# A change to a kernel

A Trainium2 kernel in raw Bass. Each change is traced through the code before it is run; then its result is given, and at the end why.

## The inputs

The reference program's inputs, by name, type and shape:

~~~text
L0_attn_x: float32 [32, 256, 128]
L0_attn_conv_w: float32 [4, 1, 128]
L0_attn_conv_b: float32 [128]
L0_attn_Wp: float32 [128, 128]
L0_attn_bp: float32 [128]
L0_attn_Ws: float32 [128, 64]
L0_attn_bs: float32 [64]
L0_attn_A_log: float32 [64]
L0_attn_dt_log: float32 [64]
L0_attn_Wo: float32 [64, 128]
L0_attn_bo: float32 [128]
L0_ffn_Wr: float32 [128, 64]
L0_ffn_br: float32 [64]
L0_ffn_Wup: float32 [64, 128, 32]
L0_ffn_bup: float32 [64, 32]
L0_ffn_Wgate: float32 [64, 128, 32]
L0_ffn_bgate: float32 [64, 32]
L0_ffn_Wdown: float32 [64, 32, 128]
L0_ffn_bdown: float32 [64, 128]
L0_c: float32 [32, 128]
L0_wmod: float32 [128, 768]
~~~

## The kernel

This version passes the check below. Parts that the changes do not touch are left out, as marked.

~~~python
from contextlib import ExitStack
import concourse.bass as bass
from concourse import mybir
F32 = mybir.dt.float32
F16 = mybir.dt.float16
I32 = mybir.dt.int32
ALU = mybir.AluOpType
ACT = mybir.ActivationFunctionType
AX = mybir.AxisListType
P = 128
CONSTS = ["ident", "ones", "same_half", "before", "from_half0", "shift_up", "pair_sum", "rank"]
CLAMP = 30.0
W_SCALE = 32.0
FS_SCALE = 4096.0
class Chain:
    def __init__(self, eng, sem, start=0):
        self.eng, self.sem, self.n = eng, sem, start
    def add(self, ins):
        ins.then_inc(self.sem, 1)
        self.n = self.n + 1
    def then_wait(self, ins):
        self.add(ins)
        self.eng.wait_ge(self.sem, self.n)
def wait_pairs(eng, sem, n):
    if not isinstance(n, int) or n > 0:
        eng.wait_ge(sem, n)
def adaln_kernel(nc, x, Wp, Ws, Wo, Wr, br, Wup, Wgate, Wdown, bdown, c, wmod, params, consts, sel_const, out):
    B, L, D = x.shape
    N = Ws.shape[1]
    E = Wr.shape[1]
    H = Wup.shape[1] // E
    TAPS = params.shape[1] - 6 - 2 * (E * H // P)
    PAIRS = B // 2
    PT = 2 * L
    TILES = PT // P
    HALF = PAIRS * L
    CH = E * H // P
# ... lines 38 to 43 left out
    BUDGET = (B * L // G) * 16
    NG = HALF // G
# ... lines 46 to 48 left out
    with ExitStack() as ctx:
        def sb(name, shape, dt=F32):
            return ctx.enter_context(nc.sbuf_tensor(name, shape, dt))
        def sem(name):
            return ctx.enter_context(nc.semaphore(name))
        bank = [ctx.enter_context(nc.psum_tensor(f"bank{k}", [P, 512], F32)) for k in range(8)]
        xres = sb("xres", [P, PAIRS * PT])
        scores = sb("scores", [P, HALF])
        h2_hi = sb("h2_hi", [P, PAIRS * PT], F16)
        h2_lo = sb("h2_lo", [P, PAIRS * PT], F16)
        cst = sb("cst", [P, 7 * P + NG + 12])
        sel = sb("sel", [P, CH * P], F16)
# ... lines 61 to 63 left out
        mod = sb("mod", [P, 6, B])
        ga_bo = sb("ga_bo", [P, B])
        sort_a, sort_b, sort_c = sb("sort_a", [P, HALF]), sb("sort_b", [P, HALF]), sb("sort_c", [P, HALF])
        wtap = sb("wtap", [P, TAPS, 2 * N])
        wp_sb, ws_sb = sb("wp_sb", [P, 2 * N]), sb("ws_sb", [P, N])
        wo_a, wo_b = sb("wo_a", [P, D]), sb("wo_b", [P, D])
        wr_sb = sb("wr_sb", [P, E])
        bd_a, bd_b = sb("bd_a", [P, D]), sb("bd_b", [P, D])
        br_row = sb("br_row", [P, E])
        par = sb("par", [P, TAPS + 6 + 2 * CH])
        conv_sb, cols = par[:, 0:TAPS], par[:, TAPS:TAPS + 3]
        ssm_in = par[:, TAPS + 3:TAPS + 6]
        bup_c, bgate_c = par[:, TAPS + 6:TAPS + 6 + CH], par[:, TAPS + 6 + CH:TAPS + 6 + 2 * CH]
        ssm = sb("ssm", [P, 24])
        c_sb, cs_sb, cT = sb("c_sb", [B, D]), sb("cs_sb", [B, D]), sb("cT", [P, B])
        tmp6 = sb("tmp6", [P, 3, 2 * B])
        bias_p = sb("bias_p", [P, 2])
        decay_row = sb("decay_row", [P, L])
# ... lines 82 to 84 left out
        s1_buf = [sort_c[:, 6 * D + k * PT:6 * D + (k + 1) * PT] for k in range(6)]
        xn1, xn2 = (v.rearrange("p (t d) -> p t d", d=D) for v in s1_buf[0:2])
# ... lines 87 to 94 left out
        lg, lgm, exl, sc = (sb(n, [P, TILES, E]) for n in ("lg", "lgm", "exl", "sc"))
# ... lines 96 to 98 left out
        ge = sort_c[:, 0:7 * NG].rearrange("p (d q) -> p d q", d=7)
# ... lines 100 to 103 left out
        oT = sort_c[:, 0:PT]
# ... lines 105 to 110 left out
        fs2 = sort_c[:, 4 * PT:5 * PT].bitcast(F16)
        fsn, eq, cum, kept = (sort_c[:, PT + k * L:PT + (k + 1) * L] for k in range(4))
        den, rden = sb("den", [P, TILES]), sb("rden", [P, 2 * TILES])
        fs_h1 = sort_c[:, 5 * PT:5 * PT + L // 2].bitcast(F16)
        def const(name):
            k = CONSTS.index(name)
            return cst[:, k * P:(k + 1) * P] if name != "rank" else cst[:, k * P:k * P + NG]
        eps_c = cst[:, 7 * P + NG:7 * P + NG + 1]
        one_c = cst[:, 7 * P + NG + 1:7 * P + NG + 2]
        expscale_c = cst[:, 7 * P + NG + 2:7 * P + NG + 3]
        topdigit_c = cst[:, 7 * P + NG + 3:7 * P + NG + 10]
        half_eps_c, newton_c = (cst[:, 7 * P + NG + 10 + k:7 * P + NG + 11 + k] for k in range(2))
        ident = const("ident")
        params_in, w_in, br_in, x_in, x_half = (sem(n) for n in ("params_in", "w_in", "br_in", "x_in", "x_half"))
        c_silu, cT_done, cT_copied, mod_done = (sem(n) for n in ("c_silu", "cT_done", "cT_copied", "mod_done"))
        biasp_done, setup_step, prep_done, ssm_step, ssm_done = (
            sem(n) for n in ("biasp_done", "setup_step", "prep_done", "ssm_step", "ssm_done"))
        zeroed, wsplit_step, wsplit_done = sem("zeroed"), sem("wsplit_step"), sem("wsplit_done")
        mv_ready, rs_step, rs_ready = ([sem(f"{n}{k}") for k in (1, 2)] for n in ("mv_ready", "rs_step", "rs_ready"))
        stat_step, norm_step, xn_ready = ([sem(f"{n}{k}") for k in (1, 2)] for n in ("stat_step", "norm_step", "xn_ready"))
        tr1_done, h_ready, proj_done, clamped, gate_step, gates_ready, psum_taken = (
            sem(n) for n in ("tr1_done", "h_ready", "proj_done", "clamped", "gate_step", "gates_ready", "psum_taken"))
        scan_step, y_ready, wo_done, att_ready, tr2_done, resid_done = (
            sem(n) for n in ("scan_step", "y_ready", "wo_done", "att_ready", "tr2_done", "resid_done"))
        tr3_done, h2_ready, split_step, split_done, router_done = (
# ... lines 136 to 143 stand in the diff
        den_done, den_step, fsn_ready, fs_hi_ready, fs2_ready = (
# ... lines 145 to 150 stand in the diff
        up_done, gate_done, fsb_done, silu_done, weighted, hi_ready, lo_ready, down_done = (
            sem(n) for n in ("up_done", "gate_done", "fsb_done", "silu_done", "weighted", "hi_ready",
                             "lo_ready", "down_done"))
        out_done, o_ready, tr5_done, fin_ready, stored = (
            sem(n) for n in ("out_done", "o_ready", "tr5_done", "fin_ready", "stored"))
        x_view = x.rearrange("(h j) (s p) d -> j h p s d", h=2, p=P)
# ... lines 157 to 163 stand in the diff
            v = t[:].rearrange("p (n a j) -> p n a j", a=2, j=j)
            return v[:, :, 0, :], v[:, :, 1, :]
        def within(t, k, first, end, j):
            v = t[:].rearrange("p (n k) -> p n k", k=k)[:, :, first:end].rearrange("p n (m a j) -> p n m a j", a=2, j=j)
            return v[:, :, :, 0, :], v[:, :, :, 1, :]
        log = HALF.bit_length() - 1
        STEPS = log * (log + 1) // 2
        sorted_in, merged_in = bufs[(STEPS - 1) % 2], bufs[STEPS % 2]
        DEEPEST = 7
        def run_pairs(eng, stages):
# ... lines 174 to 183 left out
        def run_experts(eng, experts):
            experts(0, 0, first=True)
# ... lines 186 to 195 left out
        def wait_slot_split(eng, i, k, first):
            if k >= RING:
                wait_low(eng, i, k - RING)
            elif not first:
                wait_low(eng, i - 1, k - RING + CH)
        def low_part(eng, ops, i, k, done):
            eng.wait_ge(hi_ready, i * CH + k + 1)
            wait_pairs(eng, down_done, i * CH + k + 1 - RING)
            ops.tensor_tensor(act_lo[:, k % RING, :], act[:, k % RING, :], act_hi[:, k % RING, :],
                              ALU.subtract).then_inc(done, 1)
# ... lines 206 to 226 stand in the diff
                                     x_view[bass.ds(i, 1), h].rearrange("a p s d -> (a p) s d")).then_inc(x_in, 16)
            load_pair(0)
            with sp_eng.Fori(1, PAIRS) as i:
                sp_eng.wait_ge(x_in, 32 * i)
                load_pair(i)
            def spill(i):
                for q in range(CH // GROUP):
                    sp_eng.wait_ge(gated_up, i * CH + (q + 1) * GROUP)
                    sp_eng.dma_start(h_dram[bass.ds(i, 1), q].rearrange("a p n -> (a p) n"),
# ... lines 236 to 246 stand in the diff
                sp_eng.wait_ge(spilled[q], 16 * PAIRS * CH // GROUP // SLOTS)
            def load_h(i, slot):
# ... lines 249 to 255 stand in the diff
                for q in range(CH // GROUP):
                    slot = par * (CH // GROUP) + q
                    sp_eng.wait_ge(weighted, (i - 2) * CH + (q + 1) * GROUP)
                    load_h(i, slot)
            with sp_eng.Fori(1, PAIRS // 2) as j:
                refill(2 * j, 0)
                refill(2 * j + 1, 1)
        t1_ps, proj_ps, u_ps, o_ps, t2_ps, t3_ps, lg_ps, t4_ps = bank
        @block.gpsimd
        def _(pool):
            zeros = Chain(pool, zeroed)
            for t in (wo_a[N:P, :], wo_b[0:N, :], bd_a[E:P, :], bd_b[0:E, :], hT[:]):
                zeros.then_wait(nc.gpsimd.memset(t, 0.0))
            raw = [(sort_a[:, 0:2048], up_hi, up_lo), (sort_a[:, 2048:4096], gate_hi, gate_lo),
                   (sort_b[:, 0:2048], down_hi, down_lo)]
            def split_weights(i):
                if not isinstance(i, int) or i >= WEIGHT_PIECES:
                    return
                w, hi, lo = raw[i * len(raw) // WEIGHT_PIECES]
                width = CH * P * len(raw) // WEIGHT_PIECES
# ... lines 276 to 282 stand in the diff
                nc.gpsimd.tensor_tensor(lo, w, hi, ALU.subtract).then_inc(wsplit_done, 1)
            def newton(i, which):
                r = rstd[:, which]
                pool.wait_ge(rs_ready[which], i + 1)
                steps = Chain(pool, norm_step[which], i * 3)
                steps.then_wait(nc.gpsimd.tensor_tensor(r[:, 2, :], r[:, 1, :], r[:, 1, :], ALU.mult))
                steps.then_wait(nc.gpsimd.tensor_tensor(r[:, 2, :], r[:, 3, :], r[:, 2, :], ALU.mult))
                steps.then_wait(nc.gpsimd.tensor_tensor(r[:, 2, :], r[:, 2, :], newton_c.to_broadcast([P, TILES]), ALU.add))
                nc.gpsimd.tensor_tensor(r[:, 4, :], r[:, 1, :], r[:, 2, :], ALU.mult).then_inc(rstd_ready[which], 1)
            def scan_input(i):
# ... lines 293 to 295 left out
                nc.gpsimd.tensor_tensor(bu[:], spo[:], pair_cols(ub, i % 2, L), ALU.mult).then_inc(bu_ready, 1)
            def split(i):
# ... lines 298 to 300 left out
                nc.gpsimd.tensor_tensor(pair_cols(h2_lo, i), h2[:], pair_cols(h2_hi, i),
                                        ALU.subtract).then_inc(split_done, 1)
            run_pairs(pool, ((lambda i: newton(i, 0), 1), (scan_input, 3), (lambda i: newton(i, 1), 5), (split, 6), (split_weights, 0)))
            def gate_up(i):
                for k in range(CH):
# ... lines 306 to 309 left out
                    nc.gpsimd.tensor_tensor(h, h, silu_up[:, k % 4, :], ALU.mult).then_inc(gated_up, 1)
            gate_up(0)
            with pool.Fori(1, PAIRS) as i:
                gate_up(i)
            def experts(i, par, first=False, last=False):
                for k in range(CH):
                    if k not in SPLIT_BY_DVE:
                        low_part(pool, nc.gpsimd, i, k, lo_ready)
            run_experts(pool, experts)
        @block.vector
# ... lines 320 to 356 stand in the diff
            def stats(i, which):
                v = pair_cols(xres, i).rearrange("p (t d) -> p t d", d=D)
                steps = Chain(dve, stat_step[which], i * TILES)
                V.memset(tick[:, 0:1], 0.0)
                for t in range(TILES):
                    steps.add(V.bn_stats(stat[:, which, t, :], v[:, t, :]))
                dve.wait_ge(stat_step[which], steps.n)
                V.memset(tick[:, 1:2], 0.0)
                for t in range(TILES):
                    last = V.bn_aggr(mv[:, which, t, :], stat[:, which, t, :])
# ... lines 367 to 370 left out
            def norm(i, which, xn, xn_read):
                v = pair_cols(xres, i).rearrange("p (t d) -> p t d", d=D)
# ... lines 373 to 375 left out
                for t in range(TILES):
                    last = V.tensor_scalar(xn[:, t, :], v[:, t, :], mv[:, which, t, 0:1], r[:, 4, t:t + 1],
                                           ALU.subtract, ALU.mult)
                last.then_inc(xn_ready[which], 1)
            def clamp(i):
                dve.wait_ge(proj_done, i + 1)
                wait_pairs(dve, gate_step, 2 * i - 1)
                V.tensor_scalar(tcl[:], proj_ps[:], bias_p[:, 0:1], CLAMP, ALU.add, ALU.min).then_inc(clamped, 1)
            def scan(i):
                dve.wait_ge(gates_ready, i + 1)
                V.tensor_scalar(cd[:], qd[:], -2.0, 1.0, ALU.mult, ALU.add).then_inc(scan_step, 1)
                dve.wait_ge(bu_ready, i + 1)
                V.tensor_tensor_scan(state[:], decay_row[:], bu[:], 0.0, ALU.mult, ALU.add).then_inc(scan_step, 1)
                dve.wait_ge(scan_step, 2 * i + 2)
                wait_pairs(dve, wo_done, i)
                V.tensor_tensor(y[:], cd[:], state[:], ALU.mult).then_inc(y_ready, 1)
# ... lines 392 to 396 left out
            def softmax_shift(i):
                dve.wait_ge(router_done, i + 1)
                steps = Chain(dve, sm_step, i * 4)
                steps.then_wait(V.tensor_tensor(lg[:], lg_ps[:, 0:TILES * E].rearrange("p (t e) -> p t e", e=E),
                                                br_row[:].unsqueeze(1).to_broadcast([P, TILES, E]), ALU.add))
                steps.then_wait(V.tensor_reduce(smx[:, 0, :], lg[:], AX.X, ALU.max))
                V.tensor_tensor(lgm[:], lg[:], smx[:, 0, :].unsqueeze(2).to_broadcast([P, TILES, E]),
                                ALU.subtract).then_inc(shifted, 1)
            def softmax_scale(i):
# ... lines 406 to 410 left out
                V.tensor_tensor(sc[:], exl[:], smx[:, 2, :].unsqueeze(2).to_broadcast([P, TILES, E]),
                                ALU.mult).then_inc(sc_ready, 1)
# ... lines 413 to 415 left out
            order = Chain(dve, sort_step)
            def exchange(pair_of, src, dst, *where):
                a, b = pair_of(src, *where)
                oa, ob = pair_of(dst, *where)
                order.add(V.tensor_tensor(oa, a, b, ALU.max))
                order.add(V.tensor_tensor(ob, a, b, ALU.min))
                dve.wait_ge(sort_step, order.n)
            def exchange_split(src, dst, k, j):
                a0, b0 = within(dst, k, j, 3 * j, j)[0], within(src, k, j, 3 * j, j)[1]
                a1, b1 = within(src, k, k - 3 * j, k - j, j)[0], within(dst, k, k - 3 * j, k - j, j)[1]
                order.add(V.tensor_tensor(within(dst, k, j, 3 * j, j)[1], a0, b0, ALU.min))
                order.add(V.tensor_tensor(within(dst, k, k - 3 * j, k - j, j)[0], a1, b1, ALU.max))
                outer = order.n
                a, b = within(src, k, 3 * j, k - 3 * j, j)
                oa, ob = within(dst, k, 3 * j, k - 3 * j, j)
                order.add(V.tensor_tensor(oa, a, b, ALU.max))
                order.add(V.tensor_tensor(ob, a, b, ALU.min))
                dve.wait_ge(sort_step, outer)
                order.add(V.tensor_tensor(a0, a0, b0, ALU.max))
                order.add(V.tensor_tensor(b1, a1, b1, ALU.min))
                dve.wait_ge(sort_step, order.n)
            src, dst = scores, bufs[0]
            k = 2
            while k <= HALF:
                exchange(apart, src, dst, k // 2)
                home = dst
                src, dst = dst, bufs[1] if dst is bufs[0] else bufs[0]
                j = k // 4
                while j >= 1:
# ... lines 445 to 450 stand in the diff
                        exchange(within, src, dst, k, j, k - j, j)
# ... lines 452 to 461 stand in the diff
            while j >= G:
                exchange(apart, src, dst, j)
                src, dst = dst, src
                j //= 2
            blocks = src[:].rearrange("p (q g) -> p q g", g=G)
            work = dst
            route = Chain(dve, route_step)
            route.add(V.tensor_reduce(gsum[:], blocks, AX.X, ALU.add))
            route.then_wait(V.tensor_reduce(gmin[:], blocks, AX.X, ALU.min))
            cur, bit, inc = (bits[:, k:k + 1] for k in range(3))
# ... lines 472 to 474 left out
            def search(i, n_trials, shift):
                tr, db = trials[:, 0:n_trials], digit_bits[:, 0:n_trials]
                route.then_wait(V.tensor_tensor(tr, db, cur.to_broadcast([P, n_trials]), ALU.bitwise_or))
                route.then_wait(V.tensor_tensor(ge[:, 0:n_trials, :], gsum[:].unsqueeze(1).to_broadcast([P, n_trials, NG]),
                                                tr.bitcast(F32).unsqueeze(2).to_broadcast([P, n_trials, NG]), ALU.is_ge))
                V.tensor_reduce(rc[:, 24:24 + n_trials], ge[:, 0:n_trials, :], AX.X, ALU.add).then_inc(cnt_ready, 1)
                dve.wait_ge(cnt_summed, i + 1)
                route.add(V.tensor_scalar(rc[:, 32:32 + n_trials], bank[0][:, 0:n_trials], float(BUDGET) - 0.5, None,
                                          ALU.is_ge, ALU.add, accum_out=rc[:, 40:41]))
                dve.wait_ge(route_step, route.n)
                route.then_wait(V.tensor_tensor(inc, rc[:, 40:41], digit_bits[:, 0:1], ALU.mult))
# ... lines 486 to 501 left out
            route.then_wait(V.tensor_copy(gw[:, 3, :], bank[1][:, 0:NG]))
            route.then_wait(V.tensor_tensor_scan(gw[:, 4, :], gw[:, 3, :], gw[:, 3, :], 0.0, ALU.bypass, ALU.add)
                            if False else
                            V.tensor_tensor_scan(gw[:, 4, :], const("ones")[:, 0:NG], gw[:, 3, :], 0.0, ALU.mult, ALU.add))
            route.then_wait(V.tensor_tensor(gw[:, 4, :], gw[:, 4, :], gw[:, 3, :], ALU.subtract))
            route.then_wait(V.tensor_tensor(gw[:, 4, :], gw[:, 4, :], bank[2][:, 0:NG], ALU.add))
            route.then_wait(V.tensor_copy(rc[:, 6:8], bank[3][:, 0:2]))
            route.then_wait(V.tensor_tensor(rc[:, 12:13], rc[:, 6:7], rc[:, 7:8], ALU.add))
            route.then_wait(V.tensor_scalar(rc[:, 12:13], rc[:, 12:13], -1.0, float(BUDGET), ALU.mult, ALU.add))
            route.then_wait(V.scalar_tensor_tensor(gw[:, 5, :], gw[:, 4, :], rc[:, 12:13], equal, ALU.is_lt, ALU.mult))
# ... lines 512 to 514 left out
            route.then_wait(V.tensor_copy(rc[:, 14:15], bank[4][:, 0:1]))
            route.then_wait(V.tensor_scalar(gw[:, 0, :], const("rank"), rc[:, 14:15], 2.0, ALU.is_ge, ALU.mult))
# ... lines 517 to 522 left out
            route.add(V.tensor_scalar(src[:], scores[:], thr, None, ALU.is_equal, ALU.add, accum_out=rc[:, 17:18]))
            dve.wait_ge(route_step, route.n)
            V.tensor_copy(rc[:, 18:20], rc[:, 16:18]).then_inc(rsum_ready, 1)
            dve.wait_ge(rsum_done, 2)
            route.then_wait(V.tensor_copy(rc[:, 20:22], bank[4][:, 2:4]))
            V.tensor_scalar(rc[:, 22:23], rc[:, 14:15], float(G), rc[:, 20:21], ALU.mult,
                            ALU.subtract).then_inc(fs_ready, 1)
            dve.wait_ge(fs_ready, 1)
            ties_seen, ties_wanted = rc[:, 21:22], rc[:, 22:23]
            def choose(i, part):
# ... lines 533 to 537 left out
                elif part == 1:
                    V.tensor_tensor_scan(cum[:], const("ones")[:, 0:1].to_broadcast([P, L]), eq[:], ties_seen,
                                         ALU.mult, ALU.add).then_inc(choose_step, 1)
                elif part == 2:
                    V.tensor_copy(ties_seen, cum[:, L - 1:L]).then_inc(choose_step, 1)
                elif part == 3:
                    V.scalar_tensor_tensor(eq[:], cum[:], ties_wanted, eq[:], ALU.is_le, ALU.mult).then_inc(choose_step, 1)
                elif part == 4:
                    V.scalar_tensor_tensor(kept[:], s_i, thr, eq[:], ALU.is_gt, ALU.add).then_inc(choose_step, 1)
                else:
                    if not isinstance(i, int) or i > 0:
                        dve.wait_ge(down_done, (i - 1) * CH + 1)
                    V.tensor_tensor(fsn[:], kept[:], s_i, ALU.mult).then_inc(fsn_ready, 1)
            def denominator(i, par):
                dve.wait_ge(den_done, i + 1)
                r = rden[:, par * TILES:(par + 1) * TILES]
                V.tensor_scalar(den[:], bank[6 + par][:, 0:TILES], 1e-6, None, ALU.add).then_inc(den_step, 1)
                dve.wait_ge(den_step, i + 1)
                V.reciprocal(r, den[:]).then_inc(rden_ready, 1)
            def fs_low(i, par):
                dve.wait_ge(fs_hi_ready, i + 1)
                dve.wait_ge(fsn_ready, i + 1)
                dst = fs2[:, par * PT:(par + 1) * PT]
                V.scalar_tensor_tensor(dst[E:P, 0:L], fsn[0:E, :], FS_SCALE, dst[0:E, 0:L], ALU.mult, ALU.subtract)
                V.scalar_tensor_tensor(dst[E:P, L:PT], fsn[E:P, :], FS_SCALE, fs_h1[E:P, :], ALU.mult,
                                       ALU.subtract).then_inc(fs2_ready, 1)
            def finish(i, par, tiles):
# ... lines 565 to 567 left out
                for t in tiles:
                    h, p = t // 2, t % 2
                    cut = slice(t * P, (t + 1) * P)
                    last = V.scalar_tensor_tensor(v[:, cut], bank[6 + par][:, cut], r[:, 2 * p + h:2 * p + h + 1], v[:, cut],
                                                  ALU.mult, ALU.add)
                if TILES - 1 in tiles:
                    last.then_inc(fin_ready, 1)
            def experts(i, par, first=False, last=False):
                for k in range(CH):
# ... lines 577 to 581 left out
                    wait_slot_split(dve, i, k, first)
                    V.scalar_tensor_tensor(act[:, k % RING, :], bank[k % 4][:], 1.0 / FS_SCALE,
                                           h_back[slot][:, (k % GROUP) * PT:(k % GROUP + 1) * PT],
                                           ALU.mult, ALU.mult).then_inc(weighted, 1)
# ... lines 586 to 589 left out
                    if k in (9, 10) and not first:
                        finish(i - 1, 1 - par, range(2 * (k - 9), 2 * (k - 9) + 2))
                    if k == 13 and not last:
                        denominator(i + 1, 1 - par)
                    if k == 11 and not last:
                        fs_low(i + 1, 1 - par)
            for part in range(6):
                choose(0, part)
            fs_low(0, 0)
            denominator(0, 0)
            run_experts(dve, experts)
            finish(PAIRS - 1, 1, range(TILES))
# ... lines 602 to 611 stand in the diff
            A(ssm[:, 8:10], ssm[:, 4:6], ACT.Exp).then_inc(ssm_done, 1)
            s.wait_ge(ssm_done, 1)
            A(ssm[:, 10:12], ssm[:, 8:10], ACT.Ln, bias=one_c).then_inc(ssm_done, 1)
            s.wait_ge(prep_done, 1)
            def rstd_guess(i, which):
                s.wait_ge(mv_ready[which], i + 1)
                A(rstd[:, which, 0, :], mv[:, which, :, 1], ACT.Ln, bias=eps_c).then_inc(rs_step[which], 1)
                A(rstd[:, which, 3, :], mv[:, which, :, 1], ACT.Identity, bias=half_eps_c, scale=-0.5)
                s.wait_ge(rs_step[which], i + 1)
                A(rstd[:, which, 1, :], rstd[:, which, 0, :], ACT.Exp, scale=-0.5).then_inc(rs_ready[which], 1)
            def modulate(dst, src, i, m_scale, m_shift):
                for h in range(2):
                    b = bass.ds(i + h * PAIRS, 1)
                    last = A(dst[h], src[:, h * L:(h + 1) * L], ACT.Identity, bias=m_shift[:, b], scale=m_scale[:, b])
                return last
            def affine1(i):
                s.wait_ge(tr1_done, i + 1)
                wait_pairs(s, proj_done, i)
                modulate([hT[:, h, PAD:ROW] for h in range(2)], t1_ps, i, mod[:, 1, :], mod[:, 0, :]).then_inc(h_ready, 1)
            def take_psum(i):
                s.wait_ge(proj_done, i + 1)
                wait_pairs(s, y_ready, i - 1)
                for h in range(2):
                    cut, rows = slice(h * L, (h + 1) * L), slice(h * N, (h + 1) * N)
                    A(pair_cols(ub, i % 2, L)[rows, :], u_ps[0:N, cut], ACT.Identity, bias=ssm[0:N, 16:17],
                      scale=ssm[0:N, 13:14])
                s.wait_ge(clamped, i + 1)
                for h in range(2):
                    cut, rows = slice(h * L, (h + 1) * L), slice(h * N, (h + 1) * N)
                    last = A(pair_cols(over, i % 2, L)[rows, :], proj_ps[0:N, cut], ACT.Relu, bias=bias_p[0:N, 1:2])
                last.then_inc(psum_taken, 1)
            def gates(i):
                A(ex1[:], tcl[:], ACT.Exp, scale=expscale_c).then_inc(gate_step, 1)
                s.wait_ge(gate_step, 2 * i + 1)
                A(ln_c[N:P, :], ex1[N:P, :], ACT.Ln, bias=one_c[N:P, :]).then_inc(gate_step, 1)
                wait_pairs(s, y_ready, i)
                for h in range(2):
                    cut, rows = slice(h * L, (h + 1) * L), slice(h * N, (h + 1) * N)
                    A(sp[rows, :], ex1[0:N, cut], ACT.Ln, bias=one_c[0:N, :])
                s.wait_ge(gate_step, 2 * i + 2)
                for h in range(2):
                    cut, rows = slice(h * L, (h + 1) * L), slice(h * N, (h + 1) * N)
                    last = A(qd[rows, :], ln_c[N:P, cut], ACT.Exp, scale=-1.0)
                last.then_inc(gates_ready, 1)
            def gate_attention(i):
                s.wait_ge(wo_done, i + 1)
                wait_pairs(s, tr2_done, i)
                modulate([att[:, h * L:(h + 1) * L] for h in range(2)], o_ps, i, mod[:, 2, :], ga_bo[:]).then_inc(att_ready, 1)
            def affine2(i):
# ... lines 661 to 663 left out
                modulate([h2[:, h * L:(h + 1) * L] for h in range(2)], t3_ps, i, mod[:, 4, :], mod[:, 3, :]).then_inc(h2_ready, 1)
# ... lines 665 to 671 left out
            def up_and_gate(i):
                for k in range(CH):
# ... lines 674 to 676 left out
                    A(silu_up[:, k % 4, :], bank[k % 4][:], ACT.Silu, bias=bup_c[:, k:k + 1],
                      scale=1.0 / W_SCALE).then_inc(silu_done, 1)
# ... lines 679 to 681 left out
                    A(h_ring[:, q % SLOTS, (k % GROUP) * PT:(k % GROUP + 1) * PT], bank[4 + k % 4][:], ACT.Identity,
                      bias=bgate_c[:, k:k + 1], scale=1.0 / W_SCALE).then_inc(gate_ready, 1)
# ... lines 684 to 688 left out
            s.dma_start(rc[0:E, 9:10], rc[E:P, 8:9]).then_inc(vswap_in, 16)
            s.dma_start(rc[E:P, 9:10], rc[0:E, 8:9]).then_inc(vswap_in, 16)
            def fs_high(i, par):
                s.wait_ge(fsn_ready, i + 1)
                dst = fs2[:, par * PT:(par + 1) * PT]
                A(dst[0:E, 0:L], fsn[0:E, :], ACT.Copy, scale=FS_SCALE)
                A(dst[0:E, L:PT], fsn[E:P, :], ACT.Copy, scale=FS_SCALE)
                A(fs_h1[E:P, :], fsn[E:P, :], ACT.Copy, scale=FS_SCALE).then_inc(fs_hi_ready, 1)
# ... lines 697 to 700 left out
            def gate_experts(i, par):
                s.wait_ge(out_done, i + 1)
                wait_pairs(s, tr5_done, i)
                for h in range(2):
                    last = A(oT[:, h * L:(h + 1) * L], bank[6 + par][:, h * L:(h + 1) * L], ACT.Copy,
                             scale=mod[:, 5, bass.ds(i + h * PAIRS, 1)])
                last.then_inc(o_ready, 1)
            def store(i):
                s.wait_ge(fin_ready, i + 1)
                for h in range(2):
                    s.dma_start(out_view[bass.ds(i, 1), h].rearrange("a p s d -> (a p) s d"),
                                pair_cols(xres, i)[:, h * L:(h + 1) * L].rearrange("p (s d) -> p s d", d=D)
                                ).then_inc(stored, 16)
            def experts(i, par, first=False, last=False):
                for k in range(CH):
                    high_part(i * CH + k, k)
                    if k == 5 and not first:
                        gate_experts(i - 1, 1 - par)
                    if k == 9 and not last:
                        fs_high(i + 1, 1 - par)
                    if k == 11 and not first:
                        store(i - 1)
            fs_high(0, 0)
            run_experts(s, experts)
            gate_experts(PAIRS - 1, 1)
            store(PAIRS - 1)
            s.wait_ge(stored, 32 * PAIRS)
        @block.tensor
# ... lines 729 to 742 stand in the diff
                pe.wait_ge(xn_ready[0], i + 1)
                wait_pairs(pe, h_ready, i)
                for t in range(TILES):
                    last = T(t1_ps[:, t * P:(t + 1) * P], xn1[:, t, :], ident)
                last.then_inc(tr1_done, 1)
            def project(i):
                pe.wait_ge(h_ready, i + 1)
                wait_pairs(pe, psum_taken, i)
                M(u_ps[0:N, :].rearrange("p (h t) -> p h t", h=2), ws_sb[:], hT[:, :, PAD:ROW], start=True, stop=True)
                for k in range(TAPS):
                    last = M(proj_ps[:].rearrange("p (h t) -> p h t", h=2), wtap[:, k, :], hT[:, :, k:k + L],
                             start=(k == 0), stop=(k == TAPS - 1))
                last.then_inc(proj_done, 1)
            def attention_out(i):
                pe.wait_ge(y_ready, i + 1)
                wait_pairs(pe, att_ready, i)
                M(o_ps[:, 0:L], wo_a[:], y[:], start=True, stop=True)
                M(o_ps[:, L:PT], wo_b[:], y[:], start=True, stop=True).then_inc(wo_done, 1)
# ... lines 761 to 772 left out
            def router(i):
                pe.wait_ge(h2_ready, i + 1)
                wait_pairs(pe, shifted, i)
                for h in range(2):
                    for p in range(TILES // 2):
                        t, k = h * (TILES // 2) + p, p * 2 + h
                        last = M(lg_ps[:, k * E:(k + 1) * E], h2[:, t * P:(t + 1) * P], wr_sb[:], start=True, stop=True)
# ... lines 780 to 789 left out
            def three_products(dst, w_hi, w_lo, hi, lo):
                M(dst, w_hi, hi, start=True, stop=False)
                M(dst, w_hi, lo, start=False, stop=False)
                return M(dst, w_lo, hi, start=False, stop=True)
            def up_and_gate(i):
                pe.wait_ge(split_done, i + 1)
                hi, lo = pair_cols(h2_hi, i), pair_cols(h2_lo, i)
                for k in range(CH):
                    wait_pairs(pe, silu_done, i * CH + k - 3)
                    three_products(bank[k % 4][:], chunk_w(up_hi, k), chunk_w(up_lo, k), hi, lo).then_inc(up_done, 1)
                    wait_pairs(pe, gate_ready, i * CH + k - 3)
                    three_products(bank[4 + k % 4][:], chunk_w(gate_hi, k), chunk_w(gate_lo, k), hi,
# ... lines 802 to 811 left out
            with pe.Fori(0, DIGITS) as i:
                pe.wait_ge(cnt_ready, i + 1)
                M(bank[0][:, 0:DIGIT], ones, rc[:, 24:24 + DIGIT], start=True, stop=True).then_inc(cnt_summed, 1)
            pe.wait_ge(cnt_ready, DIGITS + 1)
            M(bank[0][:, 0:1], ones, rc[:, 24:25], start=True, stop=True).then_inc(cnt_summed, 1)
            pe.wait_ge(tie_ready, 1)
            M(bank[1][:, 0:NG], const("same_half"), gw[:, 2, :], start=True, stop=True)
            M(bank[2][:, 0:NG], const("before"), gw[:, 2, :], start=True, stop=True)
            M(bank[3][:, 0:1], ones, rc[:, 4:5], start=True, stop=True)
            M(bank[3][:, 1:2], const("from_half0"), rc[:, 5:6], start=True, stop=True).then_inc(tie_done, 1)
            pe.wait_ge(rsum_ready, 1)
            M(bank[4][:, 0:1], const("pair_sum"), rc[:, 13:14], start=True, stop=True).then_inc(rsum_done, 1)
            pe.wait_ge(rsum_ready, 2)
            M(bank[4][:, 2:3], const("pair_sum"), rc[:, 18:19], start=True, stop=True)
            M(bank[4][:, 3:4], const("shift_up"), rc[:, 19:20], start=True, stop=True).then_inc(rsum_done, 1)
            def denominators(i, par):
                pe.wait_ge(fsn_ready, i + 1)
                for p in range(TILES // 2):
                    last = M(bank[6 + par][:, 2 * p:2 * p + 2], fsn[:, p * P:(p + 1) * P], const("same_half")[:, 0:P:E],
                             start=True, stop=True)
                last.then_inc(den_done, 1)
            def down(i, k, par):
                g, acc, slot = i * CH + k, bank[6 + par], k % RING
                if k == 0:
                    pe.wait_ge(rden_ready, i + 1)
                    M(acc[:, 0:L], bd_a[:], fsn[:], start=True, stop=False, skip_group_check=True)
                    M(acc[:, L:PT], bd_b[:], fsn[:], start=False, stop=False, skip_group_check=True)
                wait_low(pe, i, k)
                M(acc[:], chunk_w(down_hi, k), act_hi[:, slot, :], start=False, stop=False, skip_group_check=True)
                M(acc[:], chunk_w(down_lo, k), act_hi[:, slot, :], start=False, stop=False, skip_group_check=True)
                M(acc[:], chunk_w(down_hi, k), act_lo[:, slot, :], start=False, stop=(k == CH - 1),
                  skip_group_check=True).then_inc(out_done if k == CH - 1 else down_done, 1)
                if k == CH - 1:
                    pe.wait_ge(out_done, i + 1)
                    pe.sem_inc(down_done, 1)
            def turn5(i, par):
                pe.wait_ge(o_ready, i + 1)
                for t in range(TILES):
                    last = T(bank[6 + par][:, t * P:(t + 1) * P], oT[:, t * P:(t + 1) * P], ident)
                last.then_inc(tr5_done, 1)
            LAG = 5
            def experts(i, par, first=False, last=False):
                for k in range(CH):
# ... lines 855 to 858 left out
                    M(bank[k % 4][:], chunk_w(sel, k), fs2[:, par * PT:(par + 1) * PT],
# ... lines 860 to 862 left out
                    elif not first:
                        down(i - 1, CH - LAG + k, 1 - par)
                    if k == 7 and not first:
                        turn5(i - 1, 1 - par)
                    if k == 12 and not last:
                        if not first:
# ... lines 869 to 875 left out
def shape_constants(np):
    p = np.arange(128)
    half, e = p // 64, p % 64
    src, dst = p[:, None], p[None, :]
    same = half[:, None] == half[None, :]
    blocks = [
        src == dst,
        np.ones((128, 128), bool),
        same,
        same & (src < dst),
        (half[:, None] == 0) & (half[None, :] == 1),
        dst == src + 64,
# ... lines 888 to 895 left out
    cst = np.concatenate([np.asarray(b, np.float32) for b in blocks] + [tail, digit, newton], axis=1)
    chunk, a = np.arange(16), np.arange(128) // 32
    sel = e[:, None, None] == (4 * chunk[:, None] + a[None, :])[None]
    return cst.astype(np.float32), sel.reshape(128, 16 * 128).astype(np.float16)
def kernel(**inputs):
# ... lines 901 to 908 left out
    E, D, H = ffn["Wup"].shape
    A = 128 // H
    def by_chunk(v):
        return v.reshape(E // A, A * H).T
    twice = [_np.concatenate([attn[n], attn[n]])[:, None] for n in ("bs", "A_log", "dt_log")]
    params = _np.concatenate([attn["conv_w"][:, 0].T] + [attn[n][:, None] for n in ("conv_b", "bp", "bo")] + twice
                             + [by_chunk(ffn["bup"]), by_chunk(ffn["bgate"])], axis=1)
    given = [("x", attn["x"]), ("Wp", attn["Wp"]), ("Ws", attn["Ws"]), ("Wo", attn["Wo"]), ("Wr", ffn["Wr"]),
             ("br", ffn["br"]),
             ("Wup", ffn["Wup"].transpose(1, 0, 2).reshape(D, E * H)),
             ("Wgate", ffn["Wgate"].transpose(1, 0, 2).reshape(D, E * H)),
             ("Wdown", ffn["Wdown"].reshape(E // A, A * H, D).transpose(1, 0, 2).reshape(A * H, E // A * D)),
             ("bdown", ffn["bdown"]), ("c", _np.asarray(inputs["L0_c"])), ("wmod", _np.asarray(inputs["L0_wmod"])),
             ("params", params)]
    cst, sel = shape_constants(_np)
    for name, a in given + [("consts", cst), ("selectors", sel)]:
# ... lines 925 to 931 left out
~~~

## The check

Each version is built for the chip and then run in the instruction-level simulator with its race detector on. The run must end, and the outputs must be finite and agree with the reference within bounds. A version can fail by a data race, a semaphore race, a deadlock, NaN or inf, wrong values, a read of memory that it has not written, or a refusal by the build. The simulator fills memory that was never written with NaN and refuses most reads of bytes that still belong to an earlier tile. The race detector takes semaphore waits and drains, with what follows from them, as order. Queue order serves between TensorE's matmuls and transposes, except in the row-tile case below; on another engine it does not order a compute instruction's write after an earlier compute instruction's read, whatever the distance. It also counts as data races, when nothing orders them, two engines on one PSUM bank and 32-partition quadrant, reads included; two matmuls from different row tiles of one tiling mode into one bank and quadrant; and two Pool instructions in which different Q7 cores both read or both write the same 16 partitions, the cores being counted from each operand's start partition. A wait on an engine's compute instruction covers its earlier compute instructions. Most reads of SBUF or PSUM bytes last written under another tensor's name are refused, padding included.

## Change 1, to the kernel above

~~~diff
--- before.py
+++ after.py
@@ -136,8 +136,9 @@
             sem(n) for n in ("tr3_done", "h2_ready", "split_step", "split_done", "router_done"))
         sm_step, shifted, exp_done, norm_done, sc_ready, tr4_done, s_ready = (
             sem(n) for n in ("sm_step", "shifted", "exp_done", "norm_done", "sc_ready", "tr4_done", "s_ready"))
-        sort_step, swap_in, route_step, cnt_ready, cnt_summed = (
-            sem(n) for n in ("sort_step", "swap_in", "route_step", "cnt_ready", "cnt_summed"))
+        sort_step, route_step, cnt_ready, cnt_summed = (
+            sem(n) for n in ("sort_step", "route_step", "cnt_ready", "cnt_summed"))
+        swap_in = [sem(f"swap_in{k}") for k in range(2)]
         tie_ready, tie_done, rsum_ready, rsum_done, vswap_ready, vswap_in, fs_ready = (
             sem(n) for n in ("tie_ready", "tie_done", "rsum_ready", "rsum_done", "vswap_ready", "vswap_in", "fs_ready"))
         choose_step, rden_ready = sem("choose_step"), sem("rden_ready")
@@ -145,6 +146,7 @@
             sem(n) for n in ("den_done", "den_step", "fsn_ready", "fs_hi_ready", "fs2_ready"))
         spilled = [sem(f"spilled{k}") for k in range(SLOTS)]
         loaded = [sem(f"loaded{k}") for k in range(2 * CH // GROUP)]
+        first_in = sem("first_in")
         rstd_ready, spo_step, bu_ready = [sem(f"rstd_ready{k}") for k in (1, 2)], sem("spo_step"), sem("bu_ready")
         lo_dve, sorted_halves = sem("lo_dve"), sem("sorted_halves")
         gate_ready, gated_up = sem("gate_ready"), sem("gated_up")
@@ -157,7 +159,7 @@
         out_view = out.rearrange("(h j) (s p) d -> j h p s d", h=2, p=P)
         def pair_cols(t, i, w=PT):
             return t[:, bass.ds(i * w, w)]
-        N_PARAMS = 16 * 13
+        N_PARAMS = 16 * 8
         WEIGHT_PIECES = 6
         bufs = [sort_a, sort_b]
         def apart(t, j):
@@ -206,21 +208,10 @@
         block = ctx.enter_context(nc.Block())
         @block.sync
         def _(sp_eng):
-            def load(dst, src):
-                sp_eng.dma_start(dst, src).then_inc(params_in, 16)
-            load(cst[:], consts)
-            load(c_sb[:], c)
-            load(sort_c[:, 0:6 * D], wmod)
-            load(wp_sb[:], Wp)
-            load(ws_sb[:], Ws)
-            load(wr_sb[:], Wr)
-            load(par[:], params)
-            load(br_row[:], br.partition_broadcast(P))
-            load(sel[:], sel_const)
-            load(wo_a[0:N, :], Wo)
-            load(wo_b[N:P, :], Wo)
-            load(bd_a[0:E, :], bdown)
-            load(bd_b[E:P, :], bdown)
+            sp_eng.dma_start(c_sb[:], c).then_inc(first_in, 16)
+            sp_eng.dma_start(cst[:], consts).then_inc(first_in, 16)
+            sp_eng.dma_start(sort_c[:, 0:6 * D], wmod).then_inc(first_in, 16)
+            sp_eng.dma_start(par[:], params).then_inc(first_in, 16)
             def load_pair(i):
                 for h in range(2):
                     sp_eng.dma_start(pair_cols(xres, i)[:, h * L:(h + 1) * L].rearrange("p (s d) -> p s d", d=D),
@@ -236,11 +227,11 @@
                                      h_ring[:, q % SLOTS, :]).then_inc(spilled[q % SLOTS], 16)
             with sp_eng.Fori(0, SPILLS_AHEAD) as i:
                 spill(i)
-            sp_eng.wait_ge(sorted_halves, 1)
             for piece in range(2):
+                sp_eng.wait_ge(sorted_halves, piece + 1)
                 cut = slice(piece * HALF // 2, (piece + 1) * HALF // 2)
-                sp_eng.dma_start(sort_c[0:E, cut], sorted_in[E:P, cut]).then_inc(swap_in, 16)
-                sp_eng.dma_start(sort_c[E:P, cut], sorted_in[0:E, cut]).then_inc(swap_in, 16)
+                sp_eng.dma_start(sort_c[0:E, cut], sorted_in[E:P, cut]).then_inc(swap_in[piece], 16)
+                sp_eng.dma_start(sort_c[E:P, cut], sorted_in[0:E, cut]).then_inc(swap_in[piece], 16)
             for i in range(SPILLS_AHEAD, PAIRS):
                 spill(i)
             for q in range(SLOTS):
@@ -249,7 +240,8 @@
                 q = slot % (CH // GROUP)
                 sp_eng.dma_start(h_back[slot], h_dram[bass.ds(i, 1), q].rearrange("a p n -> (a p) n")
                                  ).then_inc(loaded[slot], 16)
-            sp_eng.wait_ge(swap_in, 64)
+            sp_eng.wait_ge(swap_in[0], 32)
+            sp_eng.wait_ge(swap_in[1], 32)
             for slot in range(2 * CH // GROUP):
                 load_h(slot // (CH // GROUP), slot)
             def refill(i, par):
@@ -276,7 +268,7 @@
                 first = i * width % (CH * P)
                 w, hi, lo = (t[:, first:first + width] for t in (w, hi, lo))
                 if i == 0:
-                    pool.wait_ge(w_in, 48)
+                    pool.wait_ge(w_in, 64)
                 steps = Chain(pool, wsplit_step, 2 * i)
                 steps.then_wait(nc.gpsimd.tensor_scalar(w, w, W_SCALE, None, ALU.mult))
                 steps.then_wait(nc.gpsimd.tensor_scalar(hi, w, 1.0, None, ALU.mult))
@@ -320,37 +312,36 @@
         def _(dve):
             V = nc.vector
             setup = Chain(dve, setup_step)
+            dve.wait_ge(first_in, 64)
+            V.tensor_scalar(ssm[:, 4:6], ssm_in[:, 1:3], CLAMP, None, ALU.min).then_inc(ssm_step, 1)
+            setup.add(V.tensor_scalar(ssm[:, 6:8], ssm_in[:, 1:3], CLAMP, 0.0, ALU.subtract, ALU.max))
+            setup.add(V.memset(decay_row[:], 0.0))
+            dve.wait_ge(cT_done, 1)
+            V.tensor_copy(cT[:], bank[0][:, 0:B]).then_inc(cT_copied, 1)
+            dve.wait_ge(ssm_done, 2)
+            dve.wait_ge(setup_step, setup.n)
+            setup.then_wait(V.tensor_tensor(ssm[:, 12:14], ssm[:, 6:8], ssm[:, 10:12], ALU.add))
+            setup.add(V.tensor_tensor(ssm[:, 16:17], ssm_in[:, 0:1], ssm[:, 13:14], ALU.mult))
+            setup.then_wait(V.tensor_tensor(ssm[:, 14:15], ssm[:, 12:13], ssm[:, 13:14], ALU.mult))
+            setup.then_wait(V.tensor_scalar(ssm[:, 15:16], ssm[:, 14:15], -1.0, 1.0, ALU.mult, ALU.add))
+            setup.add(V.tensor_scalar(decay_row[:], decay_row[:], ssm[:, 15:16], None, ALU.add))
             dve.wait_ge(params_in, N_PARAMS)
             for k in range(TAPS):
                 setup.add(V.tensor_scalar(wtap[:, k, :], wp_sb[:], conv_sb[:, k:k + 1], None, ALU.mult))
-            setup.add(V.tensor_scalar(ssm[:, 4:6], ssm_in[:, 1:3], CLAMP, None, ALU.min))
-            V.tensor_scalar(ssm[:, 6:8], ssm_in[:, 1:3], CLAMP, 0.0, ALU.subtract, ALU.max).then_inc(ssm_step, 1)
-            dve.wait_ge(ssm_done, 2)
-            dve.wait_ge(ssm_step, 1)
-            setup.then_wait(V.tensor_tensor(ssm[:, 12:14], ssm[:, 6:8], ssm[:, 10:12], ALU.add))
-            setup.then_wait(V.tensor_tensor(ssm[:, 14:15], ssm[:, 12:13], ssm[:, 13:14], ALU.mult))
-            setup.then_wait(V.tensor_scalar(ssm[:, 15:16], ssm[:, 14:15], -1.0, 1.0, ALU.mult, ALU.add))
-            setup.then_wait(V.memset(decay_row[:], 0.0))
-            setup.then_wait(V.tensor_scalar(decay_row[:], decay_row[:], ssm[:, 15:16], None, ALU.add))
-            setup.then_wait(V.tensor_tensor(ssm[:, 16:17], ssm_in[:, 0:1], ssm[:, 13:14], ALU.mult))
-            dve.wait_ge(cT_done, 1)
-            V.tensor_copy(cT[:], bank[0][:, 0:B]).then_inc(cT_copied, 1)
+            dve.wait_ge(zeroed, 5)
+            setup.add(V.tensor_scalar(bd_a[:], bd_a[:], W_SCALE, None, ALU.mult))
+            setup.add(V.tensor_scalar(bd_b[:], bd_b[:], W_SCALE, None, ALU.mult))
             dve.wait_ge(mod_done, 1)
             setup.then_wait(V.tensor_copy(mod[:], bank[1][:, 0:6 * B].rearrange("p (m b) -> p m b", b=B)))
-            for m in (1, 4):
-                setup.then_wait(V.tensor_scalar(mod[:, m, :], mod[:, m, :], 1.0, None, ALU.add))
-            for m in (2, 5):
-                setup.then_wait(V.tensor_scalar(tmp6[:, 0, 0:B], mod[:, m, :], 0.0, 2.0, ALU.is_ge, ALU.mult))
-                setup.then_wait(V.tensor_scalar(tmp6[:, 1, 0:B], mod[:, m, :], -1.0, None, ALU.mult))
-                setup.then_wait(V.tensor_tensor(tmp6[:, 2, 0:B], mod[:, m, :], tmp6[:, 1, 0:B], ALU.max))
-                setup.then_wait(V.tensor_scalar(tmp6[:, 2, 0:B], tmp6[:, 2, 0:B], 0.25, None, ALU.max))
-                setup.then_wait(V.tensor_scalar(tmp6[:, 0, 0:B], tmp6[:, 0, 0:B], 1.0, None, ALU.subtract))
-                setup.then_wait(V.tensor_tensor(mod[:, m, :], tmp6[:, 2, 0:B], tmp6[:, 0, 0:B], ALU.mult))
-            setup.then_wait(V.tensor_scalar(ga_bo[:], mod[:, 2, :], cols[:, 2:3], None, ALU.mult))
-            setup.then_wait(V.tensor_scalar(mod[:, 5, :], mod[:, 5, :], 1.0 / W_SCALE, None, ALU.mult))
-            dve.wait_ge(zeroed, 5)
-            setup.then_wait(V.tensor_scalar(bd_a[:], bd_a[:], W_SCALE, None, ALU.mult))
-            setup.then_wait(V.tensor_scalar(bd_b[:], bd_b[:], W_SCALE, None, ALU.mult))
+            gains, scales = mod[:, 2:6:3, :], mod[:, 1:5:3, :]
+            mag, sign = (tmp6[:, k, :].rearrange("p (m b) -> p m b", b=B) for k in range(2))
+            setup.add(V.tensor_scalar(sign, gains, 0.0, 2.0, ALU.is_ge, ALU.mult))
+            setup.then_wait(V.scalar_tensor_tensor(mag, gains, -1.0, gains, ALU.mult, ALU.max))
+            setup.add(V.tensor_scalar(mag, mag, 0.25, None, ALU.max))
+            setup.then_wait(V.tensor_scalar(scales, scales, 1.0, None, ALU.add))
+            setup.then_wait(V.scalar_tensor_tensor(gains, sign, -1.0, mag, ALU.add, ALU.mult))
+            setup.add(V.tensor_scalar(ga_bo[:], mod[:, 2, :], cols[:, 2:3], None, ALU.mult))
+            setup.add(V.tensor_scalar(mod[:, 5, :], mod[:, 5, :], 1.0 / W_SCALE, None, ALU.mult))
             dve.wait_ge(biasp_done, 1)
             setup.then_wait(V.tensor_tensor(bias_p[:, 0:1], bank[2][:, 0:1], cols[:, 1:2], ALU.add))
             V.tensor_scalar(bias_p[:, 1:2], bias_p[:, 0:1], CLAMP, None, ALU.subtract).then_inc(prep_done, 1)
@@ -445,6 +436,8 @@
                     if j == 1 and dst is not home:
                         ends = [t[:].rearrange("p (n k) -> p n k", k=k)[:, :, 0:k:k - 1] for t in (dst, home)]
                         order.add(V.tensor_copy(*ends))
+                    if k == HALF and j == 1:
+                        break
                     if dst is home:
                         exchange_split(src, dst, k, j)
                     else:
@@ -452,10 +445,18 @@
                     src, dst = dst, src
                     j //= 2
                 k *= 2
+            within_cols = lambda t, first, end: apart(t[:, first:end], 1)
+            exchange(within_cols, src, dst, 1, HALF // 2 + 1)
             dve.sem_inc(sorted_halves, 1)
-            dve.wait_ge(swap_in, 64)
-            order.add(V.tensor_tensor(merged_in[0:E, :], src[0:E, :], sort_c[0:E, HALF - 1::-1], ALU.max))
-            order.add(V.tensor_tensor(merged_in[E:P, :], src[E:P, :], sort_c[E:P, HALF - 1::-1], ALU.min))
+            exchange(within_cols, src, dst, HALF // 2 + 1, HALF - 1)
+            dve.sem_inc(sorted_halves, 1)
+            src, dst = dst, src
+            for piece in range(2):
+                dve.wait_ge(swap_in[piece], 32)
+                cut = slice(HALF // 2, HALF) if piece == 0 else slice(0, HALF // 2)
+                theirs = sort_c[:, HALF // 2 - 1::-1] if piece == 0 else sort_c[:, HALF - 1:HALF // 2 - 1:-1]
+                order.add(V.tensor_tensor(merged_in[0:E, cut], src[0:E, cut], theirs[0:E], ALU.max))
+                order.add(V.tensor_tensor(merged_in[E:P, cut], src[E:P, cut], theirs[E:P], ALU.min))
             dve.wait_ge(sort_step, order.n)
             src, dst = merged_in, src
             j = HALF // 2
@@ -602,10 +603,15 @@
         @block.scalar
         def _(s):
             A = nc.scalar.activation
+            loads = [(wp_sb[:], Wp), (ws_sb[:], Ws), (wr_sb[:], Wr), (br_row[:], br.partition_broadcast(P)),
+                     (wo_a[0:N, :], Wo), (wo_b[N:P, :], Wo), (bd_a[0:E, :], bdown), (bd_b[E:P, :], bdown)]
+            for dst, src in loads:
+                s.dma_start(dst, src).then_inc(params_in, 16)
             s.dma_start(sort_a[:, 0:2048], Wup).then_inc(w_in, 16)
             s.dma_start(sort_a[:, 2048:4096], Wgate).then_inc(w_in, 16)
             s.dma_start(sort_b[:, 0:2048], Wdown).then_inc(w_in, 16)
-            s.wait_ge(params_in, N_PARAMS)
+            s.dma_start(sel[:], sel_const).then_inc(w_in, 16)
+            s.wait_ge(first_in, 64)
             A(cs_sb[:], c_sb[:], ACT.Silu).then_inc(c_silu, 1)
             s.preload_act_table_set("natural_log_exp_and_others")
             s.wait_ge(ssm_step, 1)
@@ -729,14 +735,15 @@
         def _(pe):
             M = nc.tensor.matmul
             T = nc.tensor.transpose
-            pe.wait_ge(params_in, N_PARAMS)
+            pe.wait_ge(first_in, 64)
             pe.wait_ge(c_silu, 1)
             T(bank[0][:, 0:B], cs_sb[:], ident[0:B, 0:B]).then_inc(cT_done, 1)
-            M(bank[2][:, 0:1], wp_sb[:], cols[:, 0:1], start=True, stop=True).then_inc(biasp_done, 1)
             pe.wait_ge(cT_copied, 1)
             for m in range(6):
                 last = M(bank[1][:, m * B:(m + 1) * B], sort_c[:, m * D:(m + 1) * D], cT[:], start=True, stop=True)
             last.then_inc(mod_done, 1)
+            pe.wait_ge(params_in, N_PARAMS)
+            M(bank[2][:, 0:1], wp_sb[:], cols[:, 0:1], start=True, stop=True).then_inc(biasp_done, 1)
             pe.wait_ge(prep_done, 1)
             pe.wait_ge(zeroed, 5)
             def turn1(i):
~~~

### Trace

1. Hunks in order.
- Semaphores: `swap_in` becomes a list of two, and `first_in` is added.
- `N_PARAMS` goes from 16*13 to 16*8.
- Sync block: four loads (`c_sb`, `cst`, `sort_c[:, 0:6*D]`, `par`) count on `first_in`. The swap DMAs wait on `sorted_halves` per piece and count on `swap_in[piece]`. The wait before `load_h` becomes two waits of 32.
- Pool: `w_in` 48 becomes 64.
- DVE setup: reordered, with `mod` arithmetic on strided pairs and fewer waits.
- Sort: the last pass is broken off and redone as two column ranges. The merge is done in two pieces.
- ACT: eight parameter loads, the weight loads and `sel`; it waits on `first_in`.
- PE: waits on `first_in`; the `bank[2]` matmul moves behind the `bank[1]` group.

2. Counts of the load semaphores. `first_in` gets 4 DMAs, so 64 is the full total. `loads` has 8 entries, so `params_in` ends at 128 = `N_PARAMS`. `w_in` gets Wup, Wgate, Wdown, sel: 64. 4 + 8 + 1 (`sel`) = 13 matches the old list. Every wait asks for the full total, and the Trainium skill says that only the full count of a DMA semaphore means that all data has landed. No partial count is used.

3. Who reads each load, and behind which wait?
- ACT reads `c_sb`, `one_c` and `par` columns after `s.wait_ge(first_in, 64)`. It never waits on `params_in`; its printed reads include no `wp_sb`, `ws_sb`, `wr_sb`, `br_row`, `wo` or `bd` tile.
- PE reads `ident`, `cs_sb` and `sort_c` after `first_in`, and `wp_sb` after `params_in`. `ws_sb`, `wr_sb` and `wo_*` are read later still.
- DVE reads `ssm_in` and `cols` after `first_in`; `wp_sb`, `bd_*` and `br_row` after `params_in`.
- Pool's `newton_c` follows `rs_ready` from ACT, which follows `first_in`.

`sel` is the odd one: PE no longer waits on its semaphore directly. Pool waits `w_in` 64 before its first split and only then increments `wsplit_done`. Pool's `gated_up` increments come later on Pool, after it ran the splits. SP waits `gated_up` before its spills and only then issues the swap DMAs; DVE waits `swap_in[...]` and later increments `fs_ready`, `fsn_ready` and `fs2_ready`. PE's `down` and `denominators` stand behind `fsn_ready`. The exact wait before `chunk_w(sel, k)` is left out, but `fs2` is its moving operand and is made behind that DVE chain: ACT's `fs_high` waits for `fsn_ready` and writes rows 0:E, and DVE's `fs_low` writes rows E:P. The order follows from waits.

4. DMA destinations against the Pool memsets: `wo_a[0:N]` loaded and `wo_a[N:P]` zeroed; `wo_b[N:P]` and `wo_b[0:N]`; `bd_a[0:E]` and `bd_a[E:P]`; `bd_b[E:P]` and `bd_b[0:E]`. All disjoint. The queue is now ACT's, plain copies without a cast, which HWDGE allows.

5. Startup cycle? DVE: `first_in`, `ssm[:, 4:6]` with `ssm_step`, then `cT_done`. ACT: Silu gives `c_silu`, then `ssm_step` 1, Exp, Ln, `ssm_done` 2. PE: `c_silu`, transpose, `cT_done`, then `cT_copied`, six matmuls, `mod_done`, `params_in`, `biasp_done`. DVE: copy `cT`, `ssm_done` 2, `params_in`, `zeroed`, `mod_done`, `biasp_done`, `prep_done`. Each wait names something earlier that does not depend on what the waiter issues after that wait. ACT reads only `ssm[:, 4:6]` after `ssm_step` 1, and the instruction carrying that increment is the one that writes it.

6. DVE setup hazards, with `setup.n`: `ssm[:, 6:8]` 1, memset 2. `dve.wait_ge(setup_step, setup.n)` is 2, so `ssm[:, 6:8]` and `decay_row` are complete. `ssm[:, 12:14]` 3, waited. `ssm[:, 16:17]` 4 reads column 13. `ssm[:, 14:15]` 5, waited. `ssm[:, 15:16]` 6, waited. `decay_row` 7 reads column 15 and the memset result, both waited. The `wtap` and `bd` writes are independent; `bd` scaling follows `zeroed` 5 and `params_in`. The `mod` copy is waited, which covers everything before it.

7. `mod` arithmetic. `mod[:, 2:6:3, :]` picks 2 and 5; `mod[:, 1:5:3, :]` picks 1 and 4. `tmp6[:, k, :]` has 2B columns, so `(m b)` gives [P, 2, B], the same shape. `sign` is added and `mag` is then_wait, so both are complete. `mag` max 0.25 is added, `scales` is then_wait, so `mag` is complete. `gains = (sign - 1) * mag` overwrites `gains`, whose readers were all waited for, and is itself waited. `ga_bo` reads `mod[:, 2]`; `mod[:, 5]` is scaled in place; both end before the `bias_p` then_wait returns. Values equal the old ones: max(|g|, 0.25) times ±1. `scalar_tensor_tensor` inputs all start at partition 0, so the quadrant rule is met.

8. PSUM banks: `bank[0]` is read by DVE before `cT_copied`, and PE writes only `bank[1]` and `bank[2]` afterwards. DVE reads `bank[1]` after `mod_done`, while PE may be writing `bank[2]`. DVE reads `bank[2]` after `biasp_done`. No shared bank at one time; PE then waits `prep_done`.

9. Sort, last pass. Is `src` complete there, given that `exchange_split` exists because the edges may stay in `home`? `raw` uses 4096 columns of `sort_a`; with PT = 512, a HALF of 8192 would need 64 + 32 + 64 + 96 = 256 KiB for `xres`, `scores`, `h2_*` and the three sort tiles, above the limit. So HALF = 4096, log = 12, STEPS = 78. Step n writes `bufs[(n-1) % 2]`. The k = 4096 pass starts at step 67, so `home` is `bufs[0]`; j = 1024 is step 68, j = 1 is step 78. At j = 1 `dst` is `bufs[1]`, not home, and `src` is `bufs[0]` = `home`. Step 77 (j = 2) wrote columns 2..4093 of home, and columns 0, 1, 4094, 4095 were left there by step 67. So `src` is whole, and the old code would have taken the plain `within` branch too.

10. Does the replacement cover the same pairs? The end copy puts columns 0 and 4095 in `dst` before the break. `exchange(within_cols, src, dst, 1, 2049)` handles 2048 columns, pairs (1,2)..(2047,2048). The second call, 2049 to 4095, has 2046 columns, pairs (2049,2050)..(4093,4094). `apart` on a sliced view with j = 1 is even-sized both times. The break skips the swap, `k *= 2` ends the loop, and `src, dst = dst, src` then makes `src` `bufs[1]` = `sorted_in`.

11. Swap piece 0 reads `sorted_in[:, 0:2048]` after `sorted_halves` 1. The increment stands behind `exchange`'s `dve.wait_ge(sort_step, order.n)`, so the end copy and first exchange have completed. Meanwhile DVE writes columns 2049..4094 of `sort_b`: disjoint bytes. Piece 1 reads 2048..4095 after `sorted_halves` 2; column 2048 came from the first call. `sort_c` is written no earlier than after the DVE waits preceding the sort, and DVE's last passes do not touch it.

12. Merge indices. Original: column c with `sort_c` column 4095 - c. Piece 0 cut 2048..4095 needs 2047..0: `sort_c[:, 2047::-1]`. Piece 1 cut 0..2047 needs 4095..2048: `sort_c[:, 4095:2047:-1]`. Both match in 2048 elements and in which piece has landed. `swap_in[piece]` gets exactly two DMAs, 32. `merged_in` = `bufs[0]`, whose last readers were waited for in the second exchange. The next passes write `sort_b` only after both `swap_in` waits and `order.n`. Inputs pair [0:E] with [0:E] and [E:P] with [E:P]: same quadrants.

13. SP waits both `swap_in` entries before `load_h`, equal to the old 64. No printed use of `swap_in` as a single semaphore remains.

14. Balance. The riskiest new access is the piece 0 swap reading `sort_b` while DVE finishes the other columns; it closes on the column split at 2049 and the `sort_step` wait before the first `sem_inc`. The second risk is `sel` under `w_in`, closed by Pool's 64 and the chain to `fs2`. Nothing found fails; the forecast is a pass.

Verdict before the run: it passes the check (chance of passing: 88 in 100).

### Result

The version passed the check.

## Why change 1 passed

A near version failed with a semaphore race:

~~~text
SemaphoreRace: DVE (I-2200) waits for semaphore $155 swap_in >= 32, which can be met by SP (I-164) (incremented it to 16), SP (I-165) (incremented it to 32) and also by SP (I-167) (incremented it to 48), SP (I-168) (incremented it to 64): on hardware the wait may pass after either.
~~~

From that version to this one (the hunks that bear on the fault; one other is left out):

~~~diff
--- before.py
+++ after.py
@@ -137,6 +137,7 @@
         sm_step, shifted, exp_done, norm_done, sc_ready, tr4_done, s_ready = (
             sem(n) for n in ("sm_step", "shifted", "exp_done", "norm_done", "sc_ready", "tr4_done", "s_ready"))
-        sort_step, swap_in, route_step, cnt_ready, cnt_summed = (
-            sem(n) for n in ("sort_step", "swap_in", "route_step", "cnt_ready", "cnt_summed"))
+        sort_step, route_step, cnt_ready, cnt_summed = (
+            sem(n) for n in ("sort_step", "route_step", "cnt_ready", "cnt_summed"))
+        swap_in = [sem(f"swap_in{k}") for k in range(2)]
         tie_ready, tie_done, rsum_ready, rsum_done, vswap_ready, vswap_in, fs_ready = (
             sem(n) for n in ("tie_ready", "tie_done", "rsum_ready", "rsum_done", "vswap_ready", "vswap_in", "fs_ready"))
@@ -230,6 +231,6 @@
                 sp_eng.wait_ge(sorted_halves, piece + 1)
                 cut = slice(piece * HALF // 2, (piece + 1) * HALF // 2)
-                sp_eng.dma_start(sort_c[0:E, cut], sorted_in[E:P, cut]).then_inc(swap_in, 16)
-                sp_eng.dma_start(sort_c[E:P, cut], sorted_in[0:E, cut]).then_inc(swap_in, 16)
+                sp_eng.dma_start(sort_c[0:E, cut], sorted_in[E:P, cut]).then_inc(swap_in[piece], 16)
+                sp_eng.dma_start(sort_c[E:P, cut], sorted_in[0:E, cut]).then_inc(swap_in[piece], 16)
             for i in range(SPILLS_AHEAD, PAIRS):
                 spill(i)
@@ -240,5 +241,6 @@
                 sp_eng.dma_start(h_back[slot], h_dram[bass.ds(i, 1), q].rearrange("a p n -> (a p) n")
                                  ).then_inc(loaded[slot], 16)
-            sp_eng.wait_ge(swap_in, 64)
+            sp_eng.wait_ge(swap_in[0], 32)
+            sp_eng.wait_ge(swap_in[1], 32)
             for slot in range(2 * CH // GROUP):
                 load_h(slot // (CH // GROUP), slot)
@@ -450,5 +453,5 @@
             src, dst = dst, src
             for piece in range(2):
-                dve.wait_ge(swap_in, 32 * (piece + 1))
+                dve.wait_ge(swap_in[piece], 32)
                 cut = slice(HALF // 2, HALF) if piece == 0 else slice(0, HALF // 2)
                 theirs = sort_c[:, HALF // 2 - 1::-1] if piece == 0 else sort_c[:, HALF - 1:HALF // 2 - 1:-1]
~~~

The riskiest place is the first merge, which reads half of `sort_c` while the second swap piece may still be in flight. SP issues piece 1 after `sorted_halves` reaches 2, without waiting for piece 0 to land. All four swap DMAs can therefore be in flight together.

In this version `.then_inc(swap_in[piece], 16)` gives each piece its own semaphore. Exactly two DMAs reach each one, so `dve.wait_ge(swap_in[piece], 32)` asks for the whole total and can be met in one way only.

The near version counted all four on one `swap_in` and waited for `32 * (piece + 1)`. Its message says that 32 can be met by I-164 and I-165, or also by I-167 and I-168. The Trainium skill (DMA: Bandwidth & Descriptors) gives the reason: a DMA's 16 increments come from engines that finish independently, so a later DMA can fill the count of an earlier one. It asks for one semaphore per in-flight slot.

In the kernel before the change, one `swap_in` was safe: DVE and SP both waited for 64, the total of all four DMAs.

The column split holds as well. The first exchange ends at column 2048 and is waited for before the first `sem_inc`; the second writes 2049 to 4094, outside piece 0.

On a chip. No chip run of this version is shown, and a pass in the simulator leaves that open.

The trace in hindsight. The forecast was right. Step 12 decided it: "`swap_in[piece]` gets exactly two DMAs, 32" makes the wait a full total, under the rule quoted in step 2. The trace did not spell out that a single semaphore would have let piece 1 fill piece 0's count, and step 14 ranked the column split above it.

The recount agrees: 4 + 8 + 1 loads, 78 sort steps with the last pass at 67 to 78, 2048 and 2046 exchanged columns.

Step 3 rested partly on a left-out wait before `chunk_w(sel, k)`, and step 11 on unprinted waits ahead of the sort for `sort_c`; the pass settles both for the simulator only.

To carry over. When one transfer is cut into pieces that are consumed separately while several DMAs may be in flight, check that every increment a wait does not count is ordered after that wait or after the increments it counts; a semaphore per piece, waited for in full, ensures this.
